# Bounding the number of indirect gathers in flight on the Pool queue in `gather_groups`

A Trainium2 kernel in raw Bass, reviewed for correctness before it was run.

## The reference

~~~python
import numpy as np
import jax
import jax.numpy as jnp
def _softmax(x, axis=-1):
    return jax.nn.softmax(x, axis=axis)
def _gelu(x):
    return jax.nn.gelu(x, approximate=True)
def _silu(x):
    return jax.nn.silu(x)
def _sigmoid(x):
    return jax.nn.sigmoid(x)
def _layernorm(x, axis=-1, eps=1e-05):
    m = jnp.mean(x, axis=axis, keepdims=True)
    v = jnp.var(x, axis=axis, keepdims=True)
    return (x - m) / jnp.sqrt(v + eps)
def _scatter_add(tgt, idx, src, axis=0):
    return tgt.at[idx].add(src)
def _segment_sum(src, seg, n):
    return jax.ops.segment_sum(src, seg, n)
kernel_name = 'mk_gnn_preln_d4_gnn_r8_056812'
def setup_inputs(seed: int=0):
    np.random.seed(seed)
    _w = jnp.asarray
    def _rec_inputs():
        import jax
        import jax.numpy as jnp
        _gk = jax.random.key(seed)
        x = -0.000202 + 1 * jax.random.normal(jax.random.fold_in(_gk, 1), (6250, 128), jnp.float32)
        src = jax.random.randint(jax.random.fold_in(_gk, 2), (100000,), 0, 6250, jnp.int32)
        dst = jnp.minimum((6250 * jax.random.uniform(jax.random.fold_in(_gk, 3), (100000,)) ** 2.0).astype(jnp.int32), 49999)
        _o = jnp.argsort(dst, stable=True)
        src = src[_o]
        dst = dst[_o]
        edge_type_4 = jax.random.randint(jax.random.fold_in(_gk, 13), (100000,), 0, 4, jnp.int32)
        edge_type_64 = jax.random.randint(jax.random.fold_in(_gk, 14), (100000,), 0, 64, jnp.int32)
        edge_weight1 = jax.random.uniform(jax.random.fold_in(_gk, 15), (100000, 1), jnp.float32, 0.0, 1)
        return (x, src, dst, edge_type_4, edge_type_64, edge_weight1)
    x, src, dst, edge_type_4, edge_type_64, edge_weight1 = _rec_inputs()
    def _L0_gnn_setup():
        import jax, jax.numpy as jnp
        import numpy as np
        N, E, H, T = (6250, 75000, 128, 4)
        LN_EPS = 1e-05
        key = jax.random.key(seed)
        ks = jax.random.split(key, 16)
        x = jax.random.normal(ks[0], (N, H), jnp.float32)
        edge_index = jax.random.randint(ks[1], (2, E), 0, N, dtype=jnp.int64)
        edge_type = jax.random.randint(ks[2], (E,), 0, T, dtype=jnp.int64)
        s1 = 1.0 / np.sqrt(2 * H).astype(np.float32)
        s2 = 1.0 / np.sqrt(H).astype(np.float32)
        W1 = jax.random.uniform(ks[3], (T, 2 * H, H), jnp.float32, -s1, s1)
        b1 = jax.random.uniform(ks[4], (T, H), jnp.float32, -s1, s1)
        W2 = jax.random.uniform(ks[5], (T, H, H), jnp.float32, -s2, s2)
        b2 = jax.random.uniform(ks[6], (T, H), jnp.float32, -s2, s2)
        attn_w = jax.random.uniform(ks[7], (T, 2 * H), jnp.float32, -s1, s1)
        attn_b = jax.random.uniform(ks[8], (T,), jnp.float32, -s1, s1)
        w_ih = jax.random.uniform(ks[9], (3 * H, H), jnp.float32, -s2, s2)
        w_hh = jax.random.uniform(ks[10], (3 * H, H), jnp.float32, -s2, s2)
        b_ih = jax.random.uniform(ks[11], (3 * H,), jnp.float32, -s2, s2)
        b_hh = jax.random.uniform(ks[12], (3 * H,), jnp.float32, -s2, s2)
        ln_gamma = jnp.ones((H,), jnp.float32)
        ln_beta = jnp.zeros((H,), jnp.float32)
        return dict(x=x, edge_index=edge_index, edge_type=edge_type, W1=W1, b1=b1, W2=W2, b2=b2, attn_w=attn_w, attn_b=attn_b, w_ih=w_ih, w_hh=w_hh, b_ih=b_ih, b_hh=b_hh, ln_gamma=ln_gamma, ln_beta=ln_beta)
    _L0_gnn_all = _L0_gnn_setup()
    _L0_gnn_in = {k: v for k, v in _L0_gnn_all.items() if k in ('W1', 'b1', 'W2', 'b2', 'attn_w', 'attn_b', 'w_ih', 'w_hh', 'b_ih', 'b_hh', 'ln_gamma', 'ln_beta')}
    del _L0_gnn_all
    def _L1_gnn_setup():
        import jax, jax.numpy as jnp
        import numpy as np
        N, D, DEG, DEPTH = (6250, 128, 32, 1)
        ALPHA = 0.5
        key = jax.random.key(seed)
        k1, k2, k3 = jax.random.split(key, 3)
        features = jax.random.normal(k1, (N, D), dtype=jnp.float32)
        rows = jnp.repeat(jnp.arange(N), DEG)
        offsets = jnp.arange(DEG) * (N // DEG)
        cols = (jnp.arange(N)[:, None] * 13 + offsets[None, :]) % N
        cols = jnp.sort(cols, axis=1).reshape(-1)
        adj_nei = jnp.stack([rows, cols], axis=0)
        bound = float(np.sqrt(6.0 / (D + 1)))
        high_atts = jax.random.uniform(k2, (DEPTH, D), minval=-bound, maxval=bound, dtype=jnp.float32)
        diff_atts = jax.random.uniform(k3, (DEPTH, D), minval=-bound, maxval=bound, dtype=jnp.float32)
        return {'features': features, 'adj_nei': adj_nei, 'high_atts': high_atts, 'diff_atts': diff_atts}
    _L1_gnn_all = _L1_gnn_setup()
    _L1_gnn_in = {k: v for k, v in _L1_gnn_all.items() if k in ('high_atts', 'diff_atts')}
    del _L1_gnn_all
    def _L2_gnn_setup():
        import jax, jax.numpy as jnp
        import numpy as np
        N_NODES = 12500
        N_EDGES = 200000
        IN_FEAT = 128
        OUT_FEAT = 128
        NUM_RELS = 64
        NUM_BASES = 8
        key = jax.random.key(seed)
        ks = jax.random.split(key, 8)
        x = jax.random.normal(ks[0], (N_NODES, IN_FEAT), dtype=jnp.float32)
        norm = jax.random.uniform(ks[1], (N_EDGES, 1), dtype=jnp.float32)
        weight = jax.random.normal(ks[2], (NUM_BASES, IN_FEAT, OUT_FEAT), dtype=jnp.float32) * 0.05
        w_comp = jax.random.normal(ks[3], (NUM_RELS, NUM_BASES), dtype=jnp.float32) * 0.3
        h_bias = jnp.zeros((OUT_FEAT,), dtype=jnp.float32)
        loop_weight = jax.random.normal(ks[4], (IN_FEAT, OUT_FEAT), dtype=jnp.float32) * 0.05
        src = jax.random.randint(ks[5], (N_EDGES,), 0, N_NODES, dtype=jnp.int64)
        dst = jax.random.randint(ks[6], (N_EDGES,), 0, N_NODES, dtype=jnp.int64)
        etypes = jax.random.randint(ks[7], (N_EDGES,), 0, NUM_RELS, dtype=jnp.int64)
        return {'x': x, 'norm': norm, 'weight': weight, 'w_comp': w_comp, 'h_bias': h_bias, 'loop_weight': loop_weight, 'src': src, 'dst': dst, 'etypes': etypes}
    _L2_gnn_all = _L2_gnn_setup()
    _L2_gnn_in = {k: v for k, v in _L2_gnn_all.items() if k in ('weight', 'w_comp', 'h_bias', 'loop_weight')}
    del _L2_gnn_all
    def _L3_gnn_setup():
        import jax, jax.numpy as jnp
        import numpy as np
        N = 12500
        E = 200000
        D = 128
        def _gcn_conv(x, W, b, src, dst, norm, num_nodes):
            h = x @ W
            msg = h[src] * norm[:, None]
            out = jax.ops.segment_sum(msg, dst, num_segments=num_nodes)
            return out + b
        key = jax.random.key(seed)
        ks = jax.random.split(key, 8)
        x = jax.random.normal(ks[0], (N, D), dtype=jnp.float32)
        edge_index = jax.random.randint(ks[1], (2, E), 0, N, dtype=jnp.int32)
        s = 1.0 / np.sqrt(D)
        W1 = jax.random.normal(ks[2], (D, D), dtype=jnp.float32) * s
        W2 = jax.random.normal(ks[3], (D, D), dtype=jnp.float32) * s
        W3 = jax.random.normal(ks[4], (D, D), dtype=jnp.float32) * s
        b1 = jnp.zeros((D,), dtype=jnp.float32)
        b2 = jnp.zeros((D,), dtype=jnp.float32)
        b3 = jnp.zeros((D,), dtype=jnp.float32)
        return {'x': x, 'W1': W1, 'b1': b1, 'W2': W2, 'b2': b2, 'W3': W3, 'b3': b3, 'edge_index': edge_index}
    _L3_gnn_all = _L3_gnn_setup()
    _L3_gnn_in = {k: v for k, v in _L3_gnn_all.items() if k in ('W1', 'b1', 'W2', 'b2', 'W3', 'b3')}
    del _L3_gnn_all
    return {'x': x, 'src': src, 'dst': dst, 'edge_type_4': edge_type_4, 'edge_type_64': edge_type_64, 'edge_weight1': edge_weight1, 'L0_gnn_W1': _L0_gnn_in['W1'], 'L0_gnn_b1': _L0_gnn_in['b1'], 'L0_gnn_W2': _L0_gnn_in['W2'], 'L0_gnn_b2': _L0_gnn_in['b2'], 'L0_gnn_attn_w': _L0_gnn_in['attn_w'], 'L0_gnn_attn_b': _L0_gnn_in['attn_b'], 'L0_gnn_w_ih': _L0_gnn_in['w_ih'], 'L0_gnn_w_hh': _L0_gnn_in['w_hh'], 'L0_gnn_b_ih': _L0_gnn_in['b_ih'], 'L0_gnn_b_hh': _L0_gnn_in['b_hh'], 'L0_gnn_ln_gamma': _L0_gnn_in['ln_gamma'], 'L0_gnn_ln_beta': _L0_gnn_in['ln_beta'], 'L1_gnn_high_atts': _L1_gnn_in['high_atts'], 'L1_gnn_diff_atts': _L1_gnn_in['diff_atts'], 'L2_gnn_weight': _L2_gnn_in['weight'], 'L2_gnn_w_comp': _L2_gnn_in['w_comp'], 'L2_gnn_h_bias': _L2_gnn_in['h_bias'], 'L2_gnn_loop_weight': _L2_gnn_in['loop_weight'], 'L3_gnn_W1': _L3_gnn_in['W1'], 'L3_gnn_b1': _L3_gnn_in['b1'], 'L3_gnn_W2': _L3_gnn_in['W2'], 'L3_gnn_b2': _L3_gnn_in['b2'], 'L3_gnn_W3': _L3_gnn_in['W3'], 'L3_gnn_b3': _L3_gnn_in['b3']}
def reference(x, src, dst, edge_type_4, edge_type_64, edge_weight1, L0_gnn_W1, L0_gnn_b1, L0_gnn_W2, L0_gnn_b2, L0_gnn_attn_w, L0_gnn_attn_b, L0_gnn_w_ih, L0_gnn_w_hh, L0_gnn_b_ih, L0_gnn_b_hh, L0_gnn_ln_gamma, L0_gnn_ln_beta, L1_gnn_high_atts, L1_gnn_diff_atts, L2_gnn_weight, L2_gnn_w_comp, L2_gnn_h_bias, L2_gnn_loop_weight, L3_gnn_W1, L3_gnn_b1, L3_gnn_W2, L3_gnn_b2, L3_gnn_W3, L3_gnn_b3):
    import jax
    import jax.numpy as jnp
    def _L0_gnn_ref(x, edge_index, edge_type, W1, b1, W2, b2, attn_w, attn_b, w_ih, w_hh, b_ih, b_hh, ln_gamma, ln_beta):
        import jax, jax.numpy as jnp
        import numpy as np
        N, E, H, T = (6250, 75000, 128, 4)
        LN_EPS = 1e-05
        src, dst = (edge_index[0], edge_index[1])
        msg_in = jnp.concatenate([x[src], x[dst]], axis=1)
        n_types = W1.shape[0]
        msgs = jnp.zeros((msg_in.shape[0], W1.shape[2]), x.dtype)
        for t in range(n_types):
            h = jax.nn.relu(msg_in @ W1[t] + b1[t])
            m = h @ W2[t] + b2[t]
            score = jax.nn.sigmoid(msg_in @ attn_w[t] + attn_b[t])
            m = m * score[:, None]
            msgs = msgs + jnp.where((edge_type == t)[:, None], m, 0.0)
        agg = jnp.zeros_like(x).at[dst].add(msgs)
        Hd = x.shape[1]
        gi = agg @ w_ih.T + b_ih
        gh = x @ w_hh.T + b_hh
        r = jax.nn.sigmoid(gi[:, :Hd] + gh[:, :Hd])
        z = jax.nn.sigmoid(gi[:, Hd:2 * Hd] + gh[:, Hd:2 * Hd])
        n = jnp.tanh(gi[:, 2 * Hd:] + r * gh[:, 2 * Hd:])
        x_new = (1.0 - z) * n + z * x
        x_new = x_new + x
        mu = jnp.mean(x_new, axis=-1, keepdims=True)
        var = jnp.mean(jnp.square(x_new - mu), axis=-1, keepdims=True)
        return (x_new - mu) * jax.lax.rsqrt(var + LN_EPS) * ln_gamma + ln_beta
    def _L1_gnn_ref(features, adj_nei, high_atts, diff_atts):
        import jax, jax.numpy as jnp
        import numpy as np
        N, D, DEG, DEPTH = (6250, 128, 32, 1)
        ALPHA = 0.5
        n = features.shape[0]
        rows = adj_nei[0]
        cols = adj_nei[1]
        x = jnp.tanh(features)
        for l in range(high_atts.shape[0]):
            neighs = x[cols]
            score = neighs @ high_atts[l] - ALPHA * (neighs @ diff_atts[l])
            m = jax.ops.segment_max(score, rows, num_segments=n, indices_are_sorted=True)
            e = jnp.exp(score - m[rows])
            s = jax.ops.segment_sum(e, rows, num_segments=n, indices_are_sorted=True)
            att = e / s[rows]
            out = jax.ops.segment_sum(neighs * att[:, None], rows, num_segments=n, indices_are_sorted=True)
            x = jnp.tanh(out)
        return x
    def _L2_gnn_ref(x, norm, weight, w_comp, h_bias, loop_weight, src, dst, etypes):
        import jax, jax.numpy as jnp
        import numpy as np
        N_NODES = 12500
        N_EDGES = 200000
        IN_FEAT = 128
        OUT_FEAT = 128
        NUM_RELS = 64
        NUM_BASES = 8
        num_nodes = x.shape[0]
        num_bases = weight.shape[0]
        a = w_comp[etypes]
        z = x[src]
        msg = a[:, 0:1] * (z @ weight[0])
        for b in range(1, num_bases):
            msg = msg + a[:, b:b + 1] * (z @ weight[b])
        msg = msg * norm
        agg = jax.ops.segment_sum(msg, dst, num_segments=num_nodes)
        out = agg + h_bias + x @ loop_weight
        return jax.nn.relu(out)
    def _L3_gnn_ref(x, W1, b1, W2, b2, W3, b3, edge_index):
        import jax, jax.numpy as jnp
        import numpy as np
        N = 12500
        E = 200000
        D = 128
        def _gcn_conv(x, W, b, src, dst, norm, num_nodes):
            h = x @ W
            msg = h[src] * norm[:, None]
            out = jax.ops.segment_sum(msg, dst, num_segments=num_nodes)
            return out + b
        num_nodes = x.shape[0]
        loops = jnp.arange(num_nodes, dtype=edge_index.dtype)
        src = jnp.concatenate([edge_index[0], loops])
        dst = jnp.concatenate([edge_index[1], loops])
        deg = jax.ops.segment_sum(jnp.ones_like(dst, dtype=x.dtype), dst, num_segments=num_nodes)
        dis = jnp.where(deg > 0, jax.lax.rsqrt(deg), 0.0)
        norm = dis[src] * dis[dst]
        h = jax.nn.relu(_gcn_conv(x, W1, b1, src, dst, norm, num_nodes))
        h = jax.nn.relu(_gcn_conv(h, W2, b2, src, dst, norm, num_nodes))
        out = _gcn_conv(h, W3, b3, src, dst, norm, num_nodes)
        return out + x
    edge_index = jnp.stack([src, dst])
    h = jnp.maximum(_layernorm(x, axis=-1), 0.0)
    x = x + _L0_gnn_ref(h, edge_index, edge_type_4, L0_gnn_W1, L0_gnn_b1, L0_gnn_W2, L0_gnn_b2, L0_gnn_attn_w, L0_gnn_attn_b, L0_gnn_w_ih, L0_gnn_w_hh, L0_gnn_b_ih, L0_gnn_b_hh, L0_gnn_ln_gamma, L0_gnn_ln_beta)
    h = jnp.maximum(_layernorm(x, axis=-1), 0.0)
    x = x + _L1_gnn_ref(h, edge_index, L1_gnn_high_atts, L1_gnn_diff_atts)
    h = jnp.maximum(_layernorm(x, axis=-1), 0.0)
    x = x + _L2_gnn_ref(h, edge_weight1, L2_gnn_weight, L2_gnn_w_comp, L2_gnn_h_bias, L2_gnn_loop_weight, src, dst, edge_type_64)
    h = jnp.maximum(_layernorm(x, axis=-1), 0.0)
    x = x + _L3_gnn_ref(h, L3_gnn_W1, L3_gnn_b1, L3_gnn_W2, L3_gnn_b2, L3_gnn_W3, L3_gnn_b3, edge_index)
    return x
_drawn_inputs = setup_inputs
def setup_inputs(seed=0):
    import zlib
    import numpy as np
    out = dict(_drawn_inputs(seed))
    spreads = {'L0_gnn_ln_gamma': (1.0, 0.2),
     'L0_gnn_ln_beta': (0.0, 0.1),
     'L2_gnn_h_bias': (0.0, 0.296),
     'L3_gnn_b1': (0.0, 0.469),
     'L3_gnn_b2': (0.0, 0.291),
     'L3_gnn_b3': (0.0, 0.1)}
    factors = {'L0_gnn_b1': 6.501,
     'L0_gnn_attn_w': 4.303,
     'L0_gnn_attn_b': 44.163,
     'L0_gnn_b_ih': 4.19,
     'L0_gnn_b_hh': 7.21,
     'L1_gnn_diff_atts': 5.932}
    for name, (base, spread) in spreads.items():
        noise = np.random.default_rng([zlib.crc32(name.encode()), seed]).standard_normal(out[name].shape)
        drawn = base * np.exp(spread * noise) if base else spread * noise
        out[name] = jnp.asarray(drawn.astype(out[name].dtype))
    for name, factor in factors.items():
        out[name] = (out[name] * factor).astype(out[name].dtype)
    return out
~~~

## The kernel before

This version passed the check below.

Parts that the change does not touch are left out, as marked.

~~~python
import numpy as np
import concourse.bass as bass
from concourse import mybir
from contextlib import ExitStack
F32 = mybir.dt.float32
BF16 = mybir.dt.bfloat16
I32 = mybir.dt.int32
U8 = mybir.dt.uint8
ALU = mybir.AluOpType
ACT = mybir.ActivationFunctionType
AX = mybir.AxisListType.X
ds = bass.ds
P = 128
N, E, H = 6250, 100000, 128
TYPES, RELS, BASES = 4, 64, 8
EPS = 1e-5
ALPHA = 0.5
LOWEST = -1e30
NW = -(-N // P) + 1
NP = NW * P
LASTW, LASTN = N // P, N % P
SG = 8
EC = -(-E // (P * 2 * SG)) * 2 * SG
PAIRS = EC // (2 * SG)
LAST_EC = E - (P - 1) * EC
SPARE = EC - LAST_EC
G, R, R1 = 4, 4, 8
R3 = 8
STEP = G * R1
TILES = -(-(-(-E // P) + NW) // STEP) * STEP
GROUPS = TILES // G
TP = TILES + STEP
SLOTS = P * TILES
NORM_PAIRS, TAB0_PAIRS = 4, NW // 2
SORT_PAIRS = PAIRS - NORM_PAIRS - TAB0_PAIRS
FIN0_PAIRS = 8
UPD0_PAIRS = PAIRS - FIN0_PAIRS
ACT_COUNTS = 20
PF, SF = 8, 2
F_SRC, F_SRCT, F_DSTT, F_KEYT, F_KEY, F_REL, F_WEIGHT = range(7)
HW = H + 4
SW = H + 2
def bcast_mid(ap, n):
    return ap.unsqueeze(1).to_broadcast([ap.shape[0], n, ap.shape[1]])
def bcast_last(ap, n):
    return ap.unsqueeze(2).to_broadcast([ap.shape[0], ap.shape[1], n])
class Scope:
    def __init__(self, nc, name):
        self.nc, self.name, self.ctx, self.work, self.sems = nc, name, ExitStack(), ExitStack(), []
    def __enter__(self):
        self.ctx.__enter__()
        return self
    def __exit__(self, *a):
        self.work.close()
        if self.sems and a[0] is None:
            with self.nc.Block() as block:
                @block.sync
                def _(sp):
                    for semaphore in self.sems:
                        sp.sem_clear(semaphore)
        return self.ctx.__exit__(*a)
    def sb(self, name, shape, dt=F32):
        return self.ctx.enter_context(self.nc.sbuf_tensor(f"{self.name}_{name}", shape, dt))
    def ps(self, name, shape, dt=F32):
        return self.ctx.enter_context(self.nc.psum_tensor(f"{self.name}_{name}", shape, dt))
    def sem(self, name):
        self.sems.append(self.ctx.enter_context(self.nc.semaphore(f"{self.name}_{name}")))
        return self.sems[-1]
    def block(self):
        return self.work.enter_context(self.nc.Block())
def chained(engine, semaphore):
    count = [0]
    def link(instruction):
        count[0] += 1
        instruction.then_inc(semaphore, 1)
        engine.wait_ge(semaphore, count[0])
    return link
def constants(nc, K):
    with Scope(nc, "const") as s:
        init, link_s, isem = s.sem("memset_done"), s.sem("dve_step"), s.sem("iota_done")
        block = s.block()
        @block.gpsimd
        def _(pool):
            pool.iota(K["iota"][:, :], [[1, TYPES * P]], base=0, channel_multiplier=0,
                      allow_small_or_imprecise_dtypes=True).then_inc(isem, 1)
            pool.iota(K["pid"][:, :], [[0, 1]], base=0, channel_multiplier=1,
                      allow_small_or_imprecise_dtypes=True).then_inc(isem, 1)
        @block.vector
        def _(v):
            link = chained(v, link_s)
            v.memset(K["ones"][:, :], 1.0).then_inc(init, 1)
            v.wait_ge(isem, 2)
            link(v.tensor_scalar(K["ident"][:, :], K["iota"][:, 0:P], K["pid"][:, 0:1], None, ALU.is_equal))
            link(v.tensor_scalar(K["negid"][:, :], K["ident"][:, :], LOWEST, None, ALU.mult))
            link(v.tensor_scalar(K["before"][:, :], K["iota"][:, 0:P], K["pid"][:, 0:1], None, ALU.is_gt))
            v.wait_ge(init, 1)
class Scatter:
    def __init__(self, s, K, D, side, first, pairs):
        self.K, self.side, self.first, self.pairs = K, side, first, pairs
        self.fields = (PF, SF)[side]
        self.table, self.rows, self.pay = [D[f"{name}_{'ds'[side]}"] for name in ("slots", "rows", "pay")]
        self.row_ring = s.sb("row_ring", [P, 2, SG], I32)
        self.pay_ring = s.sb("pay_ring", [P, 2, SG, self.fields])
        self.brought = [s.sem(f"group_brought{z}") for z in range(2)]
        self.turns = s.sem("group_turns"), s.sem("load_turns")
        self.before = K["pairs_scattered"]
        K["pairs_scattered"] += pairs
    def load(self, sp, i, z, first):
        if not first:
            sp.wait_ge(self.K["scattered"][z], 16 * SG * (i + self.before))
            sp.sem_inc(self.turns[1], 1)
        g = 2 * i + (2 * self.first + z)
        n = self.fields
        columns, fields = (slice(g * SG, (g + 1) * SG), slice(g * SG * n, (g + 1) * SG * n)) if isinstance(i, int) \
            else (ds(g * SG, SG), ds(g * (SG * n), SG * n))
        sp.dma_start(self.row_ring[:, z, :], self.rows[:, columns]).then_inc(self.brought[z], 16)
        sp.dma_start(self.pay_ring[:, z, :, :].rearrange("p c f -> p (c f)"), self.pay[:, fields]).then_inc(self.brought[z], 16)
    def load_all(self, sp):
# ... lines 119 to 123 left out
    def wait_all(self, sp):
        for z in range(2):
            sp.wait_ge(self.K["scattered"][z], 16 * SG * (self.before + self.pairs))
    def scatter(self, pool):
        with pool.Fori(0, self.pairs) as i:
            for z in range(2):
                pool.wait_ge(self.brought[z], 32 * (i + 1))
                pool.sem_inc(self.turns[0], 1)
                for j in range(SG):
                    pool.indirect_dma_start(
                        out=self.table[:, :], out_offset=bass.IndirectOffsetOnAxis(ap=self.row_ring[:, z, j:j + 1], axis=0),
                        in_=self.pay_ring[:, z, j, :], in_offset=None).then_inc(self.K["scattered"][z], 16)
def sort_edges(nc, A, D, K):
    with Scope(nc, "sort") as s:
# ... lines 138 to 232 left out
        def _(pe):
            for side in range(2):
                pe.wait_ge(q["counted"], ACT_COUNTS * (side + 1))
                pe.wait_ge(q["others_counted"], side + 1)
                if side:
                    pe.wait_ge(q["end_copied"], 3)
                pe.matmul(pcount[:, 0, 0:NW], K["before"][:, :], cnt[:, :], start=True, stop=True)
                pe.matmul(pcount[:, 1, 0:NW], K["ones"][:, :], cnt[:, :], start=True, stop=True).then_inc(q["summed"], 1)
                pe.wait_ge(q["passed_done"], 2 * side + 1)
# ... lines 242 to 272 left out
            v.tensor_copy(dstf[:, :], dst[:, :])
            v.tensor_copy(typf[:, :], typ[:, :])
            v.tensor_copy(payd[:, :, F_REL], rel[:, :])
            v.tensor_copy(payd[:, :, F_WEIGHT], scan[:, 0, :])
            v.memset(payd[:, :, PF - 1], 0.0)
            v.tensor_scalar(wini[:, 0, :], dst[:, :], 7, None, ALU.logical_shift_right)
            link(v.tensor_scalar(wini[:, 1, :], src[:, :], 7, None, ALU.logical_shift_right))
            link(v.tensor_copy(win[:, :, :], wini[:, :, :]))
            v.tensor_copy(payd[:, :, F_SRC], srcf[:, :])
            v.tensor_copy(pays[:, :, 0], dstf[:, :])
            v.scalar_tensor_tensor(payd[:, :, F_SRCT], srcf[:, :], float(TYPES), typf[:, :], ALU.mult, ALU.add)
            v.scalar_tensor_tensor(payd[:, :, F_DSTT], dstf[:, :], float(TYPES), typf[:, :], ALU.mult, ALU.add)
            v.scalar_tensor_tensor(pays[:, :, 1], win[:, 1, :], -float(P), srcf[:, :], ALU.mult, ALU.add)
            link(v.scalar_tensor_tensor(payd[:, :, F_KEY], win[:, 0, :], -float(P), dstf[:, :], ALU.mult, ALU.add))
            link(v.scalar_tensor_tensor(payd[:, :, F_KEYT], typf[:, :], float(P), payd[:, :, F_KEY], ALU.mult, ALU.add))
            v.wait_ge(q["iota"], 2)
            for side in range(2):
                with v.Fori(0, NW) as b:
                    v.tensor_scalar(mask[:, ds(b, 1), :].rearrange("p a c -> p (a c)"), win[:, side, :],
                                    K["iota"][:, ds(b, 1)], None, ALU.is_equal).then_inc(q["mask_done"], 1)
                v.wait_ge(q["mask_done"], NW * (side + 1))
                wait(v, q["summed"], side)
                v.tensor_reduce(cnt[:, ACT_COUNTS:NW], mask[:, ACT_COUNTS:NW, :], AX, ALU.add).then_inc(q["others_counted"], 1)
                v.wait_ge(q["end_copied"], 3 * side + 1)
                link(v.tensor_scalar(nti[:, :], sums[:, 1, :], float(P - 1), None, ALU.add))
                link(v.tensor_scalar(nti[:, :], nti[:, :], 7, None, ALU.logical_shift_right))
                link(v.tensor_copy(nt[:, :], nti[:, :]))
                link(v.tensor_tensor_scan(end[:, :], nt[:, :], ones[:, 0:NW], 0.0, ALU.add, ALU.mult))
                v.nop().then_inc(q["passed_done"], 1)
                link(v.tensor_tensor(off[:, :], end[:, :], nt[:, :], ALU.subtract))
                link(v.scalar_tensor_tensor(off[:, :], off[:, :], float(P), sums[:, 0, :], ALU.mult, ALU.add))
                link(v.tensor_scalar(off[:, :], off[:, :], -1.0, None, ALU.add))
                v.wait_ge(q["end_copied"], 3 * side + 2)
                v.tensor_scalar(passed[:, :], tcol[:, :], endc[:, 0:1], None, ALU.is_ge).then_inc(q["passed_done"], 1)
                v.wait_ge(q["end_copied"], 3 * side + 3)
                link(v.tensor_scalar(winf[0:1, 1, :], winf[0:1, 0, :], float(NW - 1), None, ALU.min))
                link(v.tensor_copy(K["tile_win"][0:1, side, :], winf[0:1, 1, :]))
                link(v.memset(slot[:, :], 0.0))
                link(v.scalar_tensor_tensor(slot[:, LAST_EC:EC], win[:, side, LAST_EC:EC], float(NW), spare[:, :],
                                            ALU.is_equal, ALU.mult))
                v.nop().then_inc(q["fields"], 1)
                steps = [(0, scan_of(side)), (1, pick_of(side))]
                if side:
                    steps.append((2, add_of(v, 1)))
                for_steps(v, steps)
                v.wait_ge(q["slots_added"], NW * (side + 1))
                link(v.tensor_copy(sloti[:, :], slot[:, :]))
                v.tensor_scalar(tilei[:, :], sloti[:, :], 7, None, ALU.logical_shift_right)
                link(v.tensor_scalar(sloti[:, :], sloti[:, :], P - 1, None, ALU.bitwise_and))
                v.tensor_copy(slot[:, :], tilei[:, :])
                link(v.tensor_copy(scan[:, 0, :], sloti[:, :]))
                link(v.scalar_tensor_tensor(row[:, side, :], scan[:, 0, :], float(TILES), slot[:, :], ALU.mult, ALU.add))
                v.nop().then_inc(q["rows_done"], 1)
def wait(engine, semaphore, value):
    if not isinstance(value, int) or value > 0:
        engine.wait_ge(semaphore, value)
def for_windows(engine, body):
    for z in range(2):
        body(z, z, True)
    with engine.Fori(1, NW // 2) as i:
        for z in range(2):
            body(2 * i + z, z, False)
def for_groups(engine, stages, ring=R, groups=GROUPS):
    lags = [lag for lag, _ in stages]
    iters = groups // ring
    def step(k, i, r):
        for lag, stage in stages:
            g = k - lag
            if not isinstance(g, int) or 0 <= g < groups:
                stage(g, (r - lag) % ring, i + (r - lag) // ring)
    for k in range(min(0, *lags, 0), ring):
        step(k, k // ring, k % ring)
    with engine.Fori(1, iters - 1) as i:
        for r in range(ring):
            step(ring * i + r, i, r)
    for k in range(ring * (iters - 1), groups + max(lags)):
        step(k, k // ring, k % ring)
def index_of(slots, field):
    return slots[:, 0:TILES, field].bitcast(I32)
def gather_groups(pool, ring, freed, gathered, parts):
    for g in range(GROUPS):
        slot = g % ring
        wait(pool, freed, g - ring + 1)
        for j in range(G):
            for rows, table, slots, field in parts:
                index = slots[:, G * g + j, field:field + 1].bitcast(I32)
                pool.indirect_dma_start(out=rows[:, slot, j, :], out_offset=None, in_=table[:, :],
                                        in_offset=bass.IndirectOffsetOnAxis(ap=index, axis=0)).then_inc(gathered[slot], 16)
def flat(ap):
    return ap.rearrange("p a f -> p (a f)")
def bring_windows(pool, q, parts):
    def bring(w, z, first):
        wait(pool, q["turned"], w - 1)
        pool.sem_inc(q["turns"], 1)
        for whole, staged in parts:
            last = pool.tensor_copy(staged[:, z, :], flat(whole[:, ds(w, 1), :]))
        last.then_inc(q["brought"], 1)
    for_windows(pool, bring)
def for_steps(engine, stages):
    for_groups(engine, stages, 2, NW)
def norm_vector(v, link, q, X, Y, tmp, st, n, relu=True):
    link(v.tensor_reduce(st[:, 0, :], X[:, :, :], AX, ALU.add))
    link(v.tensor_scalar(st[:, 0, :], st[:, 0, :], 1.0 / H, None, ALU.mult))
    v.tensor_tensor(Y[:, :, :], X[:, :, :], bcast_last(st[:, 0, :], H), ALU.subtract).then_inc(q["centred"], 1)
    v.wait_ge(q["squared"], 2 * n + 1)
    link(v.tensor_reduce(st[:, 1, :], tmp[:, :, :], AX, ALU.add))
    v.tensor_scalar(st[:, 1, :], st[:, 1, :], 1.0 / H, EPS, ALU.mult, ALU.add).then_inc(q["centred"], 1)
    v.wait_ge(q["squared"], 2 * n + 2)
    link(v.reciprocal(st[:, 1, :], st[:, 2, :]))
    link(v.tensor_tensor(Y[:, :, :], Y[:, :, :], bcast_last(st[:, 1, :], H), ALU.mult))
    if relu:
        link(v.tensor_scalar(Y[:, :, :], Y[:, :, :], 0.0, None, ALU.max))
def norm_scalar(act, q, Y, tmp, st, n):
    act.wait_ge(q["centred"], 2 * n + 1)
    act.activation(tmp[:, :, :], Y[:, :, :], ACT.Square).then_inc(q["squared"], 1)
    act.wait_ge(q["centred"], 2 * n + 2)
    act.activation(st[:, 2, :], st[:, 1, :], ACT.Sqrt).then_inc(q["squared"], 1)
def load_nodes(sp, X, x, loaded):
    sp.dma_start(X[:, 0:LASTW, :], x[0:LASTW * P, :].rearrange("(w p) h -> p w h", p=P)).then_inc(loaded, 16)
    sp.dma_start(X[0:LASTN, LASTW, :], x[LASTW * P:N, :]).then_inc(loaded, 16)
def norm0(nc, A, D, K):
    with Scope(nc, "norm0") as s:
        X, tmp = s.sb("x", [P, NW, H]), s.sb("tmp", [P, NW, H])
        st = s.sb("st", [P, 3, NW])
        q = {n: s.sem(n) for n in ("cleared", "loaded", "dve", "centred", "squared")}
        part = Scatter(s, K, D, 0, SORT_PAIRS, NORM_PAIRS)
        block = s.block()
        @block.sync
        def _(sp):
            part.load(sp, 0, 0, True)
            part.load(sp, 0, 1, True)
            sp.wait_ge(q["cleared"], 1)
            load_nodes(sp, X, A["x"], q["loaded"])
            with sp.Fori(1, NORM_PAIRS) as i:
                for z in range(2):
                    part.load(sp, i, z, False)
            part.wait_all(sp)
        @block.gpsimd
        def _(pool):
            part.scatter(pool)
        @block.scalar
        def _(act):
            norm_scalar(act, q, K["h"], tmp, st, 0)
        @block.vector
        def _(v):
            v.memset(X[:, LASTW:NW, :], 0.0).then_inc(q["cleared"], 1)
            v.wait_ge(q["loaded"], 32)
            norm_vector(v, chained(v, q["dve"]), q, X, K["h"], tmp, st, 0)
def tables0(nc, A, D, K):
    with Scope(nc, "tab0") as s:
        hid = K["h"]
        wa, wb = s.sb("wa", [P, TYPES, HW]), s.sb("wb", [P, TYPES, HW])
        bias = s.sb("bias", [1, TYPES, HW])
        hs, hT = s.sb("hs", [P, 2, H]), s.sb("hT", [P, 2, P])
        oa, ob = s.sb("oa", [P, 2, TYPES * HW]), s.sb("ob", [P, 2, TYPES * HW])
        ptr = s.ps("ptr", [P, 2, 512])
        pa, pb = s.ps("pa", [P, 2, 512]), s.ps("pb", [P, 2, 512])
        q = {n: s.sem(n) for n in ("cleared", "loaded", "turned", "copied", "pa_done", "pb_done", "pa_out", "pb_out",
                                   "stores", "brought")}
        stored_a, stored_b = [s.sem(f"stored_a{z}") for z in range(2)], [s.sem(f"stored_b{z}") for z in range(2)]
        part = Scatter(s, K, D, 0, SORT_PAIRS + NORM_PAIRS, TAB0_PAIRS)
        block = s.block()
        half = TYPES * HW // 2
        taba = D["tab_src"].rearrange("(w p t) c -> w p (t c)", p=P, t=TYPES)
        tabb = D["tab_dst"].rearrange("(w p t) c -> w p (t c)", p=P, t=TYPES)
# ... lines 438 to 506 left out
def load_slots(nc, D, K):
    with Scope(nc, "slots") as s:
        loaded, cleared, indexed = s.sem("loaded"), s.sem("cleared"), s.sem("indexed")
        block = s.block()
        @block.vector
        def _(v):
            v.memset(K["slots"][:, TILES:TP, :], 0.0).then_inc(cleared, 1)
            v.wait_ge(loaded, 16)
            for field in (F_SRC, F_SRCT, F_DSTT):
                v.tensor_copy(index_of(K["slots"], field), K["slots"][:, 0:TILES, field]).then_inc(indexed, 1)
        @block.sync
        def _(sp):
            sp.dma_start(K["slots"][:, 0:TILES, :], D["slots_d"][0:SLOTS, :].rearrange("(p t) f -> p t f", t=TILES)).then_inc(loaded, 16)
            sp.wait_ge(loaded, 16)
def load_windows_of(nc, K, side, g, before=0):
    if isinstance(g, int):
        first = max(G * g - before, 0)
        at = slice(first, G * (g + 1))
    else:
        at = ds(g * G - before, G + before)
    _, windows = nc.values_load_multi_w_load_instructions(
        K["tile_win"][0:1, side, at], engines=[mybir.EngineType.DVE], min_val=0, max_val=NW - 1,
        skip_runtime_bounds_check_because="the chip clamps the windows to NW - 1 as it works them out")
    return [windows[0]] * (G + before - len(windows)) + list(windows)
def edges0(nc, A, D, K, acc):
    with Scope(nc, "edge0") as s:
# ... lines 533 to 544 left out
        stored = [s.sem(f"stored{z}") for z in range(2)]
        gathered = [K["pool_sems"].pop() for _ in range(R)]
        block = s.block()
        slots = K["slots"]
        @block.sync
        def _(sp):
# ... lines 551 to 559 left out
        def _(pool):
            gather_groups(pool, R, q["hidden_done"], gathered,
                          [(rows_s, D["tab_src"], slots, F_SRCT), (rows_d, D["tab_dst"], slots, F_DSTT)])
        @block.scalar
        def _(act):
            def relations(g, slot, turn):
                wait(act, q["rel_row"], g - 1)
                act.activation(rel[:, slot % 2, :, :], slots[:, ds(g * G, G), F_REL:F_REL + 1], ACT.Copy).then_inc(q["rel_staged"], 1)
            def hide(g, slot, turn):
                act.wait_ge(q["summed"], g + 1)
# ... lines 570 to 577 left out
        def _(v):
# ... lines 579 to 581 left out
            def sum_rows(g, slot, turn):
                v.wait_ge(gathered[slot], 32 * G * (turn + 1))
                v.tensor_tensor(rows_s[:, slot, :, :], rows_s[:, slot, :, :], rows_d[:, slot, :, :], ALU.add).then_inc(q["summed"], 1)
            def hots_of(half):
                def hots(g, slot, turn):
                    n = G // 2
                    wait(v, q["product"], G * (g - 1))
                    v.tensor_tensor(onehot[:, slot % 2, half * n:(half + 1) * n, :], bcast_mid(K["iota"][:, :], n),
                                    bcast_last(slots[:, ds(g * G + half * n, n), F_KEYT], TYPES * P), ALU.is_equal).then_inc(q["onehot_done"], 1)
                return hots
            windows = []
# ... lines 593 to 606 left out
            def coefficients(g, slot, turn):
                v.wait_ge(q["coef_sum"], g + 1)
                wait(v, stored[slot % 2], (g - slot % 2) * 8)
                v.tensor_tensor(coef[:, slot % 2, :, :], p_c[:, 0:G * BASES].rearrange("p (g b) -> p g b", g=G),
                                bcast_last(slots[:, ds(g * G, G), F_WEIGHT], BASES), ALU.mult).then_inc(q["coef_done"], 1)
            for_groups(v, [(0, sum_of(0)), (0, sum_of(1)), (-1, hots_of(0)), (-1, sum_rows), (0, sum_of(2)), (0, sum_of(3)),
                           (-1, hots_of(1)), (1, coefficients), (0, relation_hots)])
# ... lines 614 to 641 left out
def update0(nc, A, D, K, acc):
    hid = K["h"]
    with Scope(nc, "upd0") as s:
# ... lines 645 to 663 left out
        LOADS = 1 + 1 + 4
# ... lines 665 to 754 left out
def finish0(nc, A, D, K):
    X, hid = K["x"], K["h"]
    with Scope(nc, "fin0") as s:
# ... lines 758 to 760 left out
        hd = s.sb("hd", [P, 2, H])
        rows = s.sb("rows", [P, NW, HW])
        q = {n: s.sem(n) for n in ("cleared", "loaded", "dve", "centred", "squared", "ready", "tanh_done", "rows_done", "stored", "degree", "root")}
        part = Scatter(s, K, D, 1, UPD0_PAIRS, FIN0_PAIRS)
        block = s.block()
        @block.sync
        def _(sp):
# ... lines 768 to 770 left out
            load_nodes(sp, X, A["x"], q["loaded"])
            for j, n in enumerate(("L0_gnn_ln_gamma", "L0_gnn_ln_beta")):
                sp.dma_start(gb[:, j, :], A[n].rearrange("(a h) -> a h", a=1).to_broadcast([P, H])).then_inc(q["loaded"], 16)
            for j, n in enumerate(("L1_gnn_high_atts", "L1_gnn_diff_atts")):
                sp.dma_start(hd[:, j, :], A[n].to_broadcast([P, H])).then_inc(q["loaded"], 16)
            with sp.Fori(1, FIN0_PAIRS) as i:
                for z in range(2):
                    part.load(sp, i, z, False)
            sp.wait_ge(q["rows_done"], 1)
            sp.dma_start(D["tab1"].rearrange("(w p) c -> p w c", p=P), rows[:, :, :]).then_inc(q["stored"], 16)
            sp.wait_ge(q["stored"], 16)
            part.wait_all(sp)
# ... lines 783 to 786 left out
        def _(act):
            norm_scalar(act, q, hid, tmp, st, 0)
            norm_scalar(act, q, hid, tmp, st, 1)
            act.wait_ge(q["ready"], 1)
            act.activation(rows[:, :, 0:H], hid[:, :, :], ACT.Tanh).then_inc(q["tanh_done"], 1)
            act.wait_ge(q["degree"], 1)
            act.activation(K["dis"][:, :], K["dis"][:, :], ACT.Sqrt).then_inc(q["root"], 1)
        @block.vector
        def _(v):
            link = chained(v, q["dve"])
            v.memset(X[:, LASTW:NW, :], 0.0).then_inc(q["cleared"], 1)
            v.memset(rows[:, :, H + 2:HW], 0.0)
            link(v.memset(rows[:, :, H:H + 1], 1.0))
            norm_vector(v, link, q, hid, hid, tmp, st, 0, relu=False)
            v.wait_ge(q["loaded"], 16 * 6)
# ... lines 802 to 807 left out
            v.wait_ge(q["tanh_done"], 1)
            link(v.tensor_tensor(tmp[:, :, :], rows[:, :, 0:H], bcast_mid(hd[:, 0, :], NW), ALU.mult))
            v.tensor_reduce(rows[:, :, H + 1], tmp[:, :, :], AX, ALU.add).then_inc(q["rows_done"], 1)
            v.tensor_scalar(K["dis"][:, :], K["dis"][:, :], 1.0, None, ALU.add).then_inc(q["degree"], 1)
            v.wait_ge(q["root"], 1)
            v.reciprocal(K["dis"][:, :], K["dis"][:, :]).then_inc(q["dve"], 1)
def edges1(nc, D, K, acc):
    with Scope(nc, "edge1") as s:
        slots = s.sb("slots", [P, TP, SF])
        rows = s.sb("rows", [P, R1, G, HW])
        other = s.sb("other", [P, 2, G, P])
        score = s.sb("score", [P, 2, G, P])
# ... lines 820 to 831 left out
        q = {n: s.sem(n) for n in ("loaded", "cleared", "indexed", "other_done", "score_done", "score_turned",
                                   "tmax_done", "dev_done", "exp_done", "turned", "prob_done", "sums", "newmax_done",
                                   "carried", "lastmax_done", "ratio_in", "ratio_done", "scaled_done", "added",
                                   "changes", "reset_sum")}
        gathered = [K["pool_sems"].pop() for _ in range(R1)]
        block = s.block()
        @block.sync
        def _(sp):
            sp.dma_start(slots[:, 0:TILES, :], D["slots_s"][0:SLOTS, :].rearrange("(p t) f -> p t f", t=TILES)).then_inc(q["loaded"], 16)
        @block.gpsimd
        def _(pool):
            pool.wait_ge(q["indexed"], 1)
            gather_groups(pool, R1, q["sums"], gathered, [(rows, D["tab1"], slots, 0)])
        @block.scalar
        def _(act):
            act.wait_ge(q["loaded"], 16)
            act.activation(index_of(slots, 0), slots[:, 0:TILES, 0], ACT.Copy).then_inc(q["indexed"], 1)
            act.wait_ge(q["cleared"], 1)
            def scores(g, slot, turn):
                act.wait_ge(q["other_done"], g + 1)
                act.wait_ge(gathered[slot], 16 * G * (turn + 1))
                wait(act, q["score_turned"], g - 1)
                for j in range(G):
                    a = act.activation(score[:, slot % 2, j, :], other[:, slot % 2, j, :], ACT.Identity, scale=LOWEST,
                                       bias=rows[:, slot, j, H + 1:H + 2])
                a.then_inc(q["score_done"], 1)
            def exps(g, slot, turn):
# ... lines 859 to 877 left out
        def _(v):
            v.memset(slots[:, TILES:TP, :], 0.0)
            v.memset(acc[:, :, :], 0.0)
            v.memset(newmax[:, 0:1], LOWEST)
# ... lines 882 to 890 left out
            def others(g, slot, turn):
                wait(v, q["score_done"], g - 1)
                v.tensor_tensor(other[:, slot % 2, :, :], bcast_mid(K["iota"][:, 0:P], G),
                                bcast_last(slots[:, ds(g * G, G), 1], P), ALU.not_equal).then_inc(q["other_done"], 1)
            def maxima(g, slot, turn):
                z = slot % 2
# ... lines 897 to 921 left out
            def sum_of(j):
                def accumulate(g, slot, turn):
                    if j == 0:
                        windows[:] = load_windows_of(nc, K, 1, g, before=1)
                        v.wait_ge(q["scaled_done"], g + 1)
                    last, this = (flat(acc[:, ds(windows[n], 1), :]) for n in (j, j + 1))
# ... lines 928 to 933 left out
        def _(pe):
# ... lines 935 to 951 left out
            def products(g, slot, turn):
# ... lines 953 to 955 left out
                for j in range(G):
                    m = pe.matmul(p_u[:, z, j // 2, (j % 2) * HW:(j % 2) * HW + H + 1], prob[:, z, j, :], rows[:, slot, j, 0:H + 1], start=True, stop=True)
                m.then_inc(q["sums"], 1)
            for_groups(pe, [(1, turn_scores), (3, products), (2, turn_weights)], R1)
# ... lines 960 to 981 left out
def tables2(nc, A, D, K, acc):
    hid = K["h"]
    C = BASES * H
# ... lines 985 to 1051 left out
def edges2(nc, D, K, acc):
    C = BASES * H
    VB = BASES // 2
    LINKS = 1 + G * (VB - 2)
    PARTS = [0, 1, *range(VB, BASES)]
    with Scope(nc, "edge2") as s:
        rows = s.sb("rows", [P, R, G, C])
        onehot = s.sb("onehot", [P, 2, G, P])
        coef = s.sb("coef", [P, TILES, BASES])
        p_m = s.ps("p_m", [P, 2, 512])
        q = {n: s.sem(n) for n in ("loaded", "onehot_done", "chain", "scaled", "product", "added")}
        gathered = [K["pool_sems"].pop() for _ in range(R)]
        block = s.block()
        slots = K["slots"]
        @block.sync
        def _(sp):
            sp.dma_start(coef[:, :, :], D["coef"].rearrange("p (t b) -> p t b", b=BASES)).then_inc(q["loaded"], 16)
        @block.gpsimd
        def _(pool):
            gather_groups(pool, R, q["product"], gathered, [(rows, D["tab2"], slots, F_SRC)])
        @block.scalar
        def _(act):
            act.wait_ge(q["loaded"], 16)
            def scale(g, slot, turn):
                act.wait_ge(gathered[slot], 16 * G * (turn + 1))
                for j in range(G):
                    for b in range(VB, BASES):
                        part = rows[:, slot, j, b * H:(b + 1) * H]
                        a = act.activation(part, part, ACT.Copy, scale=coef[:, ds(G * g + j, 1), b])
                a.then_inc(q["scaled"], 1)
            for_groups(act, [(0, scale)])
        @block.vector
        def _(v):
            v.wait_ge(q["loaded"], 16)
            def hots(g, slot):
                wait(v, q["product"], g - 1)
                v.tensor_tensor(onehot[:, slot % 2, :, :], bcast_mid(K["iota"][:, 0:P], G),
                                bcast_last(slots[:, ds(g * G, G), F_KEY], P), ALU.is_equal).then_inc(q["onehot_done"], 1)
            def chain(g, slot, turn):
                sums = not isinstance(g, int) or g >= 2
                w = load_windows_of(nc, K, 0, g - 2) if sums else None
                v.wait_ge(gathered[slot], 16 * G * (turn + 1))
                if sums:
                    v.wait_ge(q["product"], g - 1)
                both = rows[:, slot, :, 0:2 * H].rearrange("p g (b h) -> p g b h", b=2)
                v.tensor_tensor(both, both, coef[:, ds(G * g, G), 0:2].unsqueeze(3).to_broadcast([P, G, 2, H]), ALU.mult).then_inc(q["chain"], 1)
                done = 0
                for b in range(2, VB):
                    for j in range(G):
# ... lines 1101 to 1103 left out
                        if (b, j) == (2, 0):
                            hots(g, slot)
                        first = rows[:, slot, j, 0:H]
                        v.wait_ge(q["chain"], LINKS * g + (1 if b == 2 else 2 + (b - 3) * G + j))
                        v.scalar_tensor_tensor(first, rows[:, slot, j, b * H:(b + 1) * H], coef[:, ds(G * g + j, 1), b], first,
                                               ALU.mult, ALU.add).then_inc(q["chain"], 1)
                if sums:
# ... lines 1111 to 1124 left out
        def _(pe):
            def products(g, slot, turn):
# ... lines 1127 to 1131 left out
                for j in range(G):
                    at = p_m[:, z, j * P:(j + 1) * P]
                    for n, b in enumerate(PARTS):
                        m = pe.matmul(at, onehot[:, z, j, :], rows[:, slot, j, b * H:(b + 1) * H], start=(n == 0), stop=(n == len(PARTS) - 1))
                m.then_inc(q["product"], 1)
            for_groups(pe, [(0, products)])
# ... lines 1138 to 1152 left out
def table3(nc, A, D, K, layer, own):
    hid = K["h"]
    with Scope(nc, f"tab3_{layer}") as s:
# ... lines 1156 to 1163 left out
        def _(sp):
            sp.dma_start(wt[:, :], A[f"L3_gnn_W{layer}"]).then_inc(q["loaded"], 16)
            parts = 5
            n = NW // parts
            for j in range(parts):
                sp.wait_ge(q["out"], n * (j + 1))
                sp.dma_start(tab[:, n * j:n * (j + 1), :], own[:, n * j:n * (j + 1), :]).then_inc(q["stored"], 16)
            sp.wait_ge(q["stored"], 16 * parts)
        @block.gpsimd
        def _(pool):
# ... lines 1174 to 1199 left out
def edges3(nc, D, K, layer, acc):
    with Scope(nc, f"edge3_{layer}") as s:
        rows = s.sb("rows", [P, R3, G, H])
        onehot = s.sb("onehot", [P, 2, G, P])
        psum = s.ps("psum", [P, 2, 512])
        q = {n: s.sem(n) for n in ("cleared", "onehot_done", "product", "added")}
        gathered = [K["pool_sems"].pop() for _ in range(R3)]
        block = s.block()
        slots = K["slots"]
        @block.gpsimd
        def _(pool):
            gather_groups(pool, R3, q["product"], gathered, [(rows, D[f"tab3_{layer}"], slots, F_SRC)])
        @block.vector
        def _(v):
            v.memset(acc[:, :, :], 0.0).then_inc(q["cleared"], 1)
            v.wait_ge(q["cleared"], 1)
            def hots(g, slot, turn):
                wait(v, q["product"], g - 1)
                v.tensor_tensor(onehot[:, slot % 2, :, :], bcast_mid(K["iota"][:, 0:P], G),
                                bcast_last(slots[:, ds(g * G, G), F_KEY], P), ALU.is_equal).then_inc(q["onehot_done"], 1)
            def accumulate(g, slot, turn):
                w = load_windows_of(nc, K, 0, g)
# ... lines 1222 to 1228 left out
        def _(pe):
            def products(g, slot, turn):
                pe.wait_ge(q["onehot_done"], g + 1)
                pe.wait_ge(gathered[slot], 16 * G * (turn + 1))
                wait(pe, q["added"], G * (g - 1))
                for j in range(G):
                    m = pe.matmul(psum[:, slot % 2, j * P:(j + 1) * P], onehot[:, slot % 2, j, :], rows[:, slot, j, :], start=True, stop=True)
                m.then_inc(q["product"], 1)
            for_groups(pe, [(0, products)], R3)
# ... lines 1238 to 1265 left out
def build(nc, A, out, stop=99):
    def scratch(name, shape):
        return nc.dram_tensor(name, shape, F32).ap()
    D = {
# ... lines 1270 to 1273 left out
    for side, fields in (("d", PF), ("s", SF)):
        D[f"rows_{side}"] = nc.dram_tensor(f"rows_{side}", [P, EC], I32).ap()
# ... lines 1276 to 1278 left out
    with Scope(nc, "all") as s:
        K = {
            "iota": s.sb("iota", [P, TYPES * P]), "pid": s.sb("pid", [P, 1]), "ones": s.sb("ones", [P, P]),
            "ident": s.sb("ident", [P, P]), "negid": s.sb("negid", [P, P]), "before": s.sb("before", [P, P]),
            "tile_win": s.sb("tile_win", [1, 2, TP], I32),
            "dis": s.sb("dis", [P, NW]),
            "pool_sems": [s.ctx.enter_context(nc.semaphore(f"pool_dma{n}")) for n in range(2 * R + 3 * R3 + R1)],
            "scattered": [s.ctx.enter_context(nc.semaphore(f"scattered{z}")) for z in range(2)], "pairs_scattered": 0,
# ... lines 1287 to 1291 left out
        tables0(nc, A, D, K)
        K["slots"] = s.sb("slots", [P, TP, PF])
        load_slots(nc, D, K)
        with Scope(nc, "acc0") as a:
# ... lines 1296 to 1315 left out
INPUTS = ["x", "src", "dst", "edge_type_4", "edge_type_64", "edge_weight1"] + \
# ... lines 1317 to 1319 left out
def kernel(**inputs):
# ... lines 1321 to 1327 left out
    A = {n: nc.dram_tensor(f"in_{n}", a.shape, mybir.dt.from_np(a.dtype), kind="ExternalInput").ap() for n, a in laid.items()}
    out = nc.dram_tensor("out", (N, H), F32, kind="ExternalOutput").ap()
# ... lines 1330 to 1333 left out
~~~

## The change

The change limits how many indirect row gathers the Pool queue keeps outstanding. A constant `FLIGHT = 3` sets the depth: before a gather is issued, Pool waits until the gather issued three places earlier has been counted on its ring slot's semaphore. The group, turn and position of that earlier gather are derived from a running index, so no new semaphores are needed. The edge phases that call `gather_groups` (`edges0`, `edges1`, `edges2`, `edges3`) get the bound, and the consumers' waits are unchanged.

~~~diff
--- before.py
+++ after.py
@@ -25,8 +25,9 @@
 LAST_EC = E - (P - 1) * EC
 SPARE = EC - LAST_EC
 G, R, R1 = 4, 4, 8
 R3 = 8
+FLIGHT = 3
 STEP = G * R1
 TILES = -(-(-(-E // P) + NW) // STEP) * STEP
 GROUPS = TILES // G
 TP = TILES + STEP
@@ -349,13 +350,17 @@
         step(k, k // ring, k % ring)
 def index_of(slots, field):
     return slots[:, 0:TILES, field].bitcast(I32)
 def gather_groups(pool, ring, freed, gathered, parts):
+    each = G * len(parts)
     for g in range(GROUPS):
         slot = g % ring
         wait(pool, freed, g - ring + 1)
         for j in range(G):
-            for rows, table, slots, field in parts:
+            for n, (rows, table, slots, field) in enumerate(parts):
+                before = each * g + j * len(parts) + n - FLIGHT
+                if before >= 0:
+                    pool.wait_ge(gathered[before // each % ring], 16 * (each * (before // each // ring) + before % each + 1))
                 index = slots[:, G * g + j, field:field + 1].bitcast(I32)
                 pool.indirect_dma_start(out=rows[:, slot, j, :], out_offset=None, in_=table[:, :],
                                         in_offset=bass.IndirectOffsetOnAxis(ap=index, axis=0)).then_inc(gathered[slot], 16)
 def flat(ap):
~~~

## The check

The check is the build for the chip, then a run in the instruction-level simulator with its race detector on. The run must end, and the outputs must be finite and agree with the reference within bounds. The ways it can end:

A. it passes
B. a data race: two accesses to the same memory (SBUF, PSUM or DRAM) that nothing orders, a PSUM bank conflict among them
C. a semaphore race: a wait that different increments can meet, or an increment or clear that is not ordered with a wait and can change what the wait sees
D. deadlock or hang: instructions wait on each other for ever, whether the build finds the cycle, the simulator stops, or the run times out
E. NaN or inf turns up in an output or on the way
F. wrong values: finite, but they differ from the reference by more than the check allows
G. a read of memory that was never written or still holds another tile's data, or an access out of bounds
H. the build refuses the kernel: no space, an operand or instruction that the hardware rules do not allow, or a check of the builder such as low-precision accumulation
I. the chip stops the program with an error

## The review, before the run

**Semaphore `gathered[slot]`, the place that deserves the least trust.** Each gather of a group ends in `.then_inc(gathered[slot], 16)`, so `each = G * len(parts)` gathers share one semaphore. That is 8 in `edges0` and 4 in the other phases.

Until now the consumers waited only for a whole group. Examples are `v.wait_ge(gathered[slot], 32 * G * (turn + 1))` and `16 * G * (turn + 1)`. No gather of the next turn can be issued on that slot before `freed`, so only one set of increments could meet those waits.

The new `pool.wait_ge(gathered[before // each % ring], 16 * (... + before % each + 1))` waits for a count in the middle of a group. At running index 3, Pool waits for `gathered[0] >= 16` while gathers 0, 1 and 2 are all in flight on `gathered[0]`. Together they can post 48. The value 16 can be reached by gather 1 alone, or by parts of all three, while gather 0 is unfinished.

The Trainium skill's "DMA: Bandwidth & Descriptors" states that a DMA's sixteen increments come from engines that finish independently. It adds that two DMAs in flight on one semaphore can satisfy a wait meant for the first, and asks for one semaphore per in-flight slot. Issue from one queue does not order completions.

The ambiguity recurs throughout:
- With `each = 8`, targets at positions 0 to 6 have a later gather outstanding on the same semaphore. Only position 7 is an exact total.
- With `each = 4`, positions 0, 1 and 2 are ambiguous and position 3 is exact.

Elsewhere the visible code avoids this shape. `brought`, `scattered` and `stored` are split by parity, and the loads are waited for as totals such as `16 * 6`. No shown line relies on a partial count with several DMAs outstanding.

No data depends on the new wait, since it is only a throttle. A detector that judges only memory accesses would therefore accept it. One that judges the wait itself would reject it at the fourth gather of `edges0`.

**Count arithmetic.** `GROUPS = 832 / 4 = 208`. `before // each` gives the group, `% ring` the slot, `// ring` the turn and `% each` the position. The cumulative target `16 * (each * turn + position + 1)` equals the nominal count through that gather. This is right.

**Deadlock.** The target gather was issued earlier on the same queue, and its completion needs no consumer. Because 3 is below 4, it lies in the current or previous group, so it never aliases a reused ring slot. The existing wait on `freed` is unchanged. Safe.

**Row buffers.** `rows[:, slot, j, :]` is still overwritten only after `wait(pool, freed, g - ring + 1)`. Consumers still wait for the full group. Extra Pool waits cannot remove an ordering, so no memory race is added.

**Semaphore lifetime.** Each phase pops fresh entries from `pool_sems`. The count `2 * R + 3 * R3 + R1 = 40` covers two rings of 4, one of 8 and three of 8. They are not in `Scope.sems`, so the scope exit does not clear them. The largest count is 52 * 8 * 16 = 6656 in `edges0`.

**Indices and loop form.** `g`, `j` and `n` are Python integers, so every wait value is static. The guard `before >= 0` skips the first three gathers. The loop variable `n` shadows nothing in the function.

**Shapes, dtypes, uninitialised reads, numerics.** The DMA operands, index column and tables are unchanged, and no arithmetic is touched. NaN and wrong values have no new source.

**Build.** The change adds Pool waits and uses no memory or operand form that was not already accepted.

Chances: A 33%, B 2%, C 58%, D 2%, E 0.5%, F 1%, G 0.5%, H 2%, I 1%.

Forecast: C.

## The result

The version failed with a semaphore race.

~~~text
SemaphoreRace: Pool (I-1420) waits for semaphore $139 pool_dma39 >= 16, which can be met by Pool (I-1411) (incremented it to 16) and also by Pool (I-1417) (incremented it to 48): on hardware the wait may pass after either.
~~~

## The repair

A later version passed the same check. Against the failing version:

~~~diff
--- before.py
+++ after.py
@@ -20,19 +20,18 @@
 NP = NW * P
 LASTW, LASTN = N // P, N % P
 SG = 8
 EC = -(-E // (P * 2 * SG)) * 2 * SG
 PAIRS = EC // (2 * SG)
 LAST_EC = E - (P - 1) * EC
 SPARE = EC - LAST_EC
 G, R, R1 = 4, 4, 8
 R3 = 8
-FLIGHT = 3
 STEP = G * R1
 TILES = -(-(-(-E // P) + NW) // STEP) * STEP
 GROUPS = TILES // G
 TP = TILES + STEP
 SLOTS = P * TILES
 NORM_PAIRS, TAB0_PAIRS = 4, NW // 2
 SORT_PAIRS = PAIRS - NORM_PAIRS - TAB0_PAIRS
 FIN0_PAIRS = 8
 UPD0_PAIRS = PAIRS - FIN0_PAIRS
@@ -345,27 +344,26 @@
         step(k, k // ring, k % ring)
     with engine.Fori(1, iters - 1) as i:
         for r in range(ring):
             step(ring * i + r, i, r)
     for k in range(ring * (iters - 1), groups + max(lags)):
         step(k, k // ring, k % ring)
 def index_of(slots, field):
     return slots[:, 0:TILES, field].bitcast(I32)
 def gather_groups(pool, ring, freed, gathered, parts):
-    each = G * len(parts)
+    each = 16 * G * len(parts)
     for g in range(GROUPS):
         slot = g % ring
         wait(pool, freed, g - ring + 1)
         for j in range(G):
-            for n, (rows, table, slots, field) in enumerate(parts):
-                before = each * g + j * len(parts) + n - FLIGHT
-                if before >= 0:
-                    pool.wait_ge(gathered[before // each % ring], 16 * (each * (before // each // ring) + before % each + 1))
+            if j == G // 2 and g:
+                pool.wait_ge(gathered[(g - 1) % ring], each * ((g - 1) // ring + 1))
+            for rows, table, slots, field in parts:
                 index = slots[:, G * g + j, field:field + 1].bitcast(I32)
                 pool.indirect_dma_start(out=rows[:, slot, j, :], out_offset=None, in_=table[:, :],
                                         in_offset=bass.IndirectOffsetOnAxis(ap=index, axis=0)).then_inc(gathered[slot], 16)
 def flat(ap):
     return ap.rearrange("p a f -> p (a f)")
 def bring_windows(pool, q, parts):
     def bring(w, z, first):
         wait(pool, q["turned"], w - 1)
         pool.sem_inc(q["turns"], 1)
~~~

## Which parts matter

Each of these was run through the same check:

- only the part of the repair at lines 354 to 354 (from `each = G * len(parts)`) of the failing version: failed with a semaphore race, as before
- only the part of the repair at lines 359 to 362 (from `for n, (rows, table, slots, field) in enumerate(parts):`) of the failing version: failed with a semaphore race, as before
- the repair without its part at lines 29 to 29 (from `FLIGHT = 3`) of the failing version: passed the check
- the repair without its part at lines 354 to 354 (from `each = G * len(parts)`) of the failing version: failed with a semaphore race, as before

## Why

**The fault.** These two lines cause it:

`before = each * g + j * len(parts) + n - FLIGHT`
`pool.wait_ge(gathered[before // each % ring], 16 * (each * (before // each // ring) + before % each + 1))`

All gathers of one group increment one semaphore through `.then_inc(gathered[slot], 16)`. The new wait asks for a count in the middle of that group while later gathers on the same semaphore are still in flight.

**How the message comes about.** `pool_sems` holds `2 * R + 3 * R3 + R1 = 40` semaphores, and `.pop()` takes from the end. So `pool_dma39` is `gathered[0]` of the first edge phase that is built. A target of 16 on slot 0 needs turn 0 and position 0, which is `before = 0`, running index 3.

By then gathers 0, 1 and 2 have been issued, and their nominal counts are 16, 32 and 48. I-1411, which reaches 16, is gather 0. I-1417, which reaches 48, is gather 2. I-1420 is the wait at index 3.

Pool has waited for none of the three, so nothing orders their completions. The sixteen units may come from gather 0, from a later gather, or from parts of several. This is the first new wait of the phase, and it already fails.

The same shape recurs at every position that has a later gather outstanding on its slot. With `each = 8` only position 7 is exact, and with `each = 4` only position 3.

**What the repair changes.** Pool now waits once per group from the second group on, at `if j == G // 2 and g:`, for `each * ((g - 1) // ring + 1)` on `gathered[(g - 1) % ring]`, with `each = 16 * G * len(parts)`. That is the cumulative count of that semaphore once the whole previous group has arrived.

All increments that can be posted there by then are needed to reach it. Gathers of the current group use another slot, and that slot's next turn has not been issued. Only complete arrival meets the wait.

**What the runs of parts decide.** Both the new wait and the new `each` are needed.
- Line 354 alone leaves the old wait in place. With `each = 128` or 64, index 3 still gives `before = 0` and a target of 16, and the race remains.
- Lines 359 to 362 alone leave `each` at 8 or 4. At `g = 1` the wait is for 8 or 4 on a semaphore whose group total is 128 or 64, so any of several gathers can meet it.
- The repair without line 354 keeps that small target and fails as well.
- Removing `FLIGHT` is tidying: the repair that leaves the constant in place passes.

**Cure or silence.** It is a cure, because the wait now proves what it asks for. The price is a looser bound. Just before each wait, the first half of the current group and the whole previous group may be in flight. By count, the peak is one and a half groups: 12 gathers with two tables and 6 with one, against the 3 intended.

**Not settled.** The printed message names one ambiguous wait, so the later ones are inferred from the arithmetic. A depth of exactly 3 with one semaphore per gather in flight might also pass; that is not run. No run shows what the bound gains in speed.

## On a chip

The Trainium skill's "DMA: Bandwidth & Descriptors" says that increments of two DMAs in flight on one semaphore can fill a wait meant for the first, so on a chip this wait could pass while gather 0 is unfinished. By the code the harm is to the throttle only: Pool may have more than three gathers unfinished, while the consumers shown still wait for whole-group totals and `freed` still guards reuse of the rows. No chip run is shown.

## The review in hindsight

The review named the cause and chose the right letter. The deciding step was to put numbers into the first new wait: "At running index 3, Pool waits for `gathered[0] >= 16` while gathers 0, 1 and 2 are all in flight on `gathered[0]`. Together they can post 48." The tool reports the same 16 and 48. It also separated this wait from the consumers' whole-group waits, which explains why the earlier version passed with the same shared semaphores.

Its remark that only position 7, or 3 with one table, is an exact total points at the form the repair took: wait for the total of a finished group. It held back a third of the chance in case the detector judged memory accesses alone; the run shows that the wait itself is judged, although no data depends on it. The printed code and the runs show no step of the argument to be wrong.

## What to carry to other kernels

When a wait is added on a semaphore that several DMAs in flight share, list everything that could have been posted there by that moment. Check whether its value needs every one of those increments; a value in the middle can be met by a later DMA, even when all were issued from one queue in order. This holds for a wait that only throttles, too: the check judges the wait and not just the data behind it. When such a wait is rewritten, check that its unit agrees: here a group total counted in gathers instead of increments of 16 failed with a semaphore race too.
